# A change to a kernel

A Trainium2 kernel in Tile for eight cores. Each change is traced through the code before it is run; then its result is given, and at the end why.

## The inputs

From the reference program:

~~~python
kernel_name = 'mk_perceiver_d1_seqx_r4_394631'
~~~

The reference program's inputs, by name, type and shape, before any split over the cores:

~~~text
x: bfloat16 [128, 32, 256]
ctx_768: bfloat16 [128, 257, 192]
L0_xattn_Wq: bfloat16 [256, 512]
L0_xattn_Wk: bfloat16 [192, 512]
L0_xattn_Wv: bfloat16 [192, 512]
L0_xattn_Wo: bfloat16 [512, 256]
L0_xattn_bo: bfloat16 [256]
L0_attn_ln_g: bfloat16 [256]
L0_attn_ln_b: bfloat16 [256]
L0_attn_Wx: bfloat16 [256, 256]
L0_attn_Ww: bfloat16 [256, 256]
L0_attn_bw: bfloat16 [256]
L0_attn_Wk: bfloat16 [256, 256]
L0_attn_Wv: bfloat16 [256, 256]
L0_attn_Wr: bfloat16 [256, 256]
L0_attn_Wo: bfloat16 [256, 256]
L0_ffn_U1: bfloat16 [256, 64]
L0_ffn_V1: bfloat16 [64, 1024]
L0_ffn_b1: bfloat16 [1024]
L0_ffn_U2: bfloat16 [1024, 64]
L0_ffn_V2: bfloat16 [64, 256]
L0_ffn_b2: bfloat16 [256]
~~~

## The kernel

This version passes the check below.

~~~python
import numpy as np
import ml_dtypes
import concourse.bass as bass
from concourse import mybir
BF = mybir.dt.bfloat16
F32 = mybir.dt.float32
U32 = mybir.dt.uint32
AF = mybir.ActivationFunctionType
OP = mybir.AluOpType
EPS = 1e-5
def input_shard_spec():
    s = ("core_a", "core_b", "hbm")
    return {"x": (s, None, None), "ctx_768": (s, None, None)}
def _consts():
    ident = np.eye(128)
    mr = np.zeros((128, 256))
    mk = np.zeros((128, 256))
    sel = np.zeros((128, 256))
    for b in range(4):
        o = 32 * b
        for i in range(16):
            t = 16 + i
            c = b * 16 + i
            mr[o + 16:o + t + 1, c] = -1
            sel[o + t, c] = -1
            mk[o + i + 1:o + 16, c] = -1
        for k in range(2):
            m = 8 + 16 * k
            for i in range(8):
                c = 64 + b * 16 + k * 8 + i
                mr[o + m:o + m + i + 1, c] = -1
                sel[o + m + i, c] = -1
                s = m - 8 + i
                mk[o + s + 1:o + m, c] = -1
        for t in range(32):
            m = (t // 8) * 8 + 4
            c = 128 + b * 32 + t
            sel[o + t, c] = -1
            if t >= m:
                mr[o + m:o + t + 1, c] = -1
                mk[o + m:o + t + 1, c] = 1
            else:
                mr[o + t + 1:o + m, c] = 1
                mk[o + t + 1:o + m, c] = -1
    big = np.concatenate([mr, mk, sel], axis=1)
    selz = np.zeros((128, 8, 64))
    maskl = np.zeros((128, 4, 32))
    maskv = np.zeros((128, 8))
    for h in range(8):
        selz[64, h] = 1
        for b in range(4):
            selz[96 + h * 4 + b, h] = 1
            maskl[96 + h * 4 + b, b] = 1
            for g in range(4):
                maskv[g * 32 + h * 4 + b, h] = 1
    maskk = np.zeros((128, 4, 8, 4))
    for t in range(4):
        for half in range(2):
            maskk[64 * half:64 * half + 64, t, 2 * t + half, :] = 1
    e0 = np.zeros((128, 128))
    e0[0] = 1
    allc = np.concatenate([ident, big, selz.reshape(128, 512), maskl.reshape(128, 128), maskv,
                           maskk.reshape(128, 128), e0], axis=1).astype(ml_dtypes.bfloat16)
    dm = np.zeros((128, 2, 32), np.float32)
    for b in range(4):
        for s in range(32):
            for t in range(s, (s // 8) * 8 + 8):
                dm[32 * b + s, :, t] = 1
    return allc, dm.reshape(128, 64)
def kernel(tc, ins, outs):
    nc = tc.nc
    out = outs[0]
    allc_np, dm_np = _consts()
    allc_d = nc.inline_tensor(allc_np, name="allc_tbl")
    dm_d = nc.inline_tensor(dm_np, name="dm_tbl")
    NCC = allc_np.shape[1]
    with tc.sbuf_pool(name="w", bufs=1) as wp, tc.sbuf_pool(name="a", bufs=2) as ap, \
            tc.psum_pool(name="ps", bufs=1) as pp:
        V, S, G, T = nc.vector, nc.scalar, nc.gpsimd, nc.tensor
        def W(shape, dt, name):
            return wp.tile(shape, dt, name=name)
        def MM(shape, dt, name, tag="ma"):
            return pp.tile(shape, dt, name=name, tag=tag, bufs=2)
        S.preload_act_table_set("natural_log_exp_and_others")
        x_sb = W([128, 4, 256], BF, "x_sb")
        nc.sync.dma_start(out=x_sb[:], in_=ins["x"][:, :, :].flatten_outer_dims().rearrange("(g p) d -> p g d", p=128))
        ident = W([128, 128], BF, "ident")
        nc.scalar.dma_start(out=ident[:], in_=allc_d[:, 0:128])
        wk = W([128, 2, 512], BF, "wk")
        wq = W([128, 2, 512], BF, "wq")
        nc.sync.dma_start(out=wq[:], in_=ins["L0_xattn_Wq"][:, :].rearrange("(k p) c -> p k c", p=128))
        nc.scalar.dma_start(out=wk[:, 0, :], in_=ins["L0_xattn_Wk"][0:128, :])
        nc.scalar.dma_start(out=wk[0:64, 1, :], in_=ins["L0_xattn_Wk"][128:192, :])
        ctx = W([128, 16, 2, 256], BF, "ctx")
        cd = ins["ctx_768"]
        q2 = W([128, 16, 8, 32], BF, "q2")
        cl = W([16, 256], BF, "cl")
        V.memset(cl[:, 192:256], 0.0)
        V.memset(wk[64:128, 1, :], 0.0)
        for b0 in range(0, 16, 4):
            V.memset(ctx[:, b0:b0 + 4, :, 192:256], 1.0)
        V.memset(q2[64:128, 0:4], 0.0)
        def load_ctx(g):
            n = 2 if g == 0 else 4
            for b in range(4 * g, 4 * g + 4, n):
                for j in range(2):
                    nc.sync.dma_start(out=ctx[:, b:b + n, j, 0:192],
                                      in_=cd[b:b + n, j:256:2, :].rearrange("b p d -> p b d"))
        load_ctx(0)
        nc.scalar.dma_start(out=cl[:, 0:192], in_=cd[:, 256, :])
        tb = W([128, 904], BF, "tb")
        nc.sync.dma_start(out=tb[:], in_=allc_d[:, 896:1800])
        klbd = W([128, 4, 4, 128], BF, "klbd")
        G.memset(klbd[:, :, :, 0:96], 0.0)
        wv1 = W([128, 512], BF, "wv1")
        nc.sync.dma_start(out=wv1[:], in_=ins["L0_xattn_Wv"][0:128, :])
        wv2 = W([128, 512], BF, "wv2")
        w2x = W([128, 4, 512], BF, "w2x")
        G.memset(wv2[64:128], 0.0)
        G.memset(w2x[64:96], 0.0)
        nc.sync.dma_start(out=wv2[0:64, :], in_=ins["L0_xattn_Wv"][128:192, :])
        nc.sync.dma_start(out=w2x[0:64], in_=ins["L0_xattn_Wv"][128:192, :].unsqueeze(1).to_broadcast([64, 4, 512]))
        wo = W([128, 4, 256], BF, "wo")
        nc.sync.dma_start(out=wo[:], in_=ins["L0_xattn_Wo"][:, :].rearrange("(t p) d -> p t d", p=128))
        bo = W([128, 256], BF, "bo")
        nc.sync.dma_start(out=bo[:], in_=ins["L0_xattn_bo"][:].partition_broadcast(128))
        load_ctx(1)
        ws = {}
        def load_ws(n):
            ws[n] = W([128, 2, 256], BF, "a" + n)
            nc.sync.dma_start(out=ws[n][:], in_=ins["L0_attn_" + n][:, :].rearrange("(k p) c -> p k c", p=128))
        for n in ("Wx", "Ww", "Wr"):
            load_ws(n)
        lng = W([128, 2], BF, "lng")
        lnb = W([128, 2], BF, "lnb")
        nc.sync.dma_start(out=lng[:], in_=ins["L0_attn_ln_g"][:].rearrange("(k p) -> p k", p=128))
        nc.sync.dma_start(out=lnb[:], in_=ins["L0_attn_ln_b"][:].rearrange("(k p) -> p k", p=128))
        bw = W([128, 256], BF, "bw")
        G.memset(bw[:], 0.0)
        nc.sync.dma_start(out=bw[0:1, :], in_=ins["L0_attn_bw"][:].unsqueeze(0))
        mm_ = W([128, 768], BF, "mm_")
        load_ws("Wk")
        load_ws("Wv")
        nc.sync.dma_start(out=mm_[:], in_=allc_d[:, 128:896])
        G.memset(q2[64:128, 4:16], 0.0)
        dm = W([128, 64], F32, "dm")
        nc.sync.dma_start(out=dm[:], in_=dm_d[:, :])
        load_ws("Wo")
        load_ctx(2)
        load_ctx(3)
        u1 = W([128, 2, 128], BF, "u1")
        v1 = W([65, 1024], BF, "v1")
        u2 = W([128, 8, 128], BF, "u2")
        v2 = W([65, 256], BF, "v2")
        PT = W([65, 4, 128], BF, "PT")
        QT = W([65, 4, 128], BF, "QT")
        def load_ffn():
            G.memset(u1[:], 0.0)
            G.memset(u2[:], 0.0)
            G.memset(PT[64:65], 1.0)
            G.memset(QT[64:65], 1.0)
            nc.gpsimd.dma_start(out=u1[:, :, 0:64], in_=ins["L0_ffn_U1"][:, :].rearrange("(k p) c -> p k c", p=128))
            nc.gpsimd.dma_start(out=v1[0:64, :], in_=ins["L0_ffn_V1"][:, :])
            nc.gpsimd.dma_start(out=v1[64:65, :], in_=ins["L0_ffn_b1"][:].unsqueeze(0))
            nc.gpsimd.dma_start(out=u2[:, :, 0:64], in_=ins["L0_ffn_U2"][:, :].rearrange("(k p) c -> p k c", p=128))
            nc.gpsimd.dma_start(out=v2[0:64, :], in_=ins["L0_ffn_V2"][:, :])
            nc.gpsimd.dma_start(out=v2[64:65, :], in_=ins["L0_ffn_b2"][:].unsqueeze(0))
        mrk = mm_[:, 0:512]
        msel = mm_[:, 512:768]
        selz = tb[:, 0:512].rearrange("p (h c) -> p h c", h=8)
        maskl = tb[:, 512:640]
        maskv = tb[:, 640:648]
        maskk = tb[:, 648:776].rearrange("p (t h b) -> p t h b", t=4, h=8)
        e0 = tb[:, 776:904]
        NB = 2
        K16 = [W([128, 2, 4, 32], BF, "K16_%d" % i) for i in range(NB)]
        K80 = [W([128, 2, 4, 32], BF, "K80_%d" % i) for i in range(NB)]
        K81 = [W([128, 2, 4, 32], BF, "K81_%d" % i) for i in range(NB)]
        Ac = [W([128, 2, 2, 32], BF, "Ac_%d" % i) for i in range(NB)]
        Abd = [W([128, 2, 2, 4, 32], BF, "Abd_%d" % i) for i in range(NB)]
        def rec_zero():
          for i in range(NB):
            for z in (K16[i], K80[i], K81[i], Ac[i], Abd[i]):
                G.memset(z[:], 0.0)
        def layernorm(src, dst, pre, fold2=False):
            st = ap.tile([128, 6], F32, name=pre + "st")
            V.bn_stats(out=st[:], in_=src)
            mv = ap.tile([128, 2], F32, name=pre + "mv")
            V.bn_aggr(out=mv[:], in_=st[:])
            lv = ap.tile([128, 1], F32, name=pre + "lv")
            vv = ap.tile([128, 1], F32, name=pre + "vv")
            if fold2:
                V.tensor_scalar(vv[:], mv[:, 1:2], 1.0 + EPS, EPS * EPS, OP.mult, OP.add)
            else:
                V.tensor_scalar(vv[:], mv[:, 1:2], EPS, None, OP.add)
            S.activation(lv[:], vv[:], AF.Ln)
            rs = ap.tile([128, 1], F32, name=pre + "rs")
            S.activation(rs[:], lv[:], AF.Exp, scale=-0.5)
            V.tensor_scalar(dst, src, mv[:, 0:1], rs[:], OP.subtract, OP.mult)
        qT = W([128, 4, 512], BF, "qT")
        q1 = W([128, 16, 8, 32], BF, "q1")
        wkT = W([128, 4, 256], BF, "wkT")
        def queries(g):
            xn = ap.tile([128, 256], BF, name="xn")
            layernorm(x_sb[:, g, :], xn[:], "l1")
            xnT_ps = MM([128, 2, 128], BF, "xnT_ps")
            for k in range(2):
                T.transpose(xnT_ps[:, k, :], xn[:, k * 128:(k + 1) * 128], ident[:])
            xnT = ap.tile([128, 2, 128], BF, name="xnT")
            V.tensor_copy(xnT[:], xnT_ps[:])
            if g == 0:
                wkT_ps = MM([128, 4, 2, 128], BF, "wkT_ps", tag="st")
                for t in range(4):
                    for k in range(2):
                        T.transpose(wkT_ps[:, t, k, :], wk[:, k, t * 128:(t + 1) * 128], ident[:])
                S.copy(wkT[:], wkT_ps[:].rearrange("p t k c -> p t (k c)"))
            q_ps = MM([128, 4, 128], F32, "q_ps")
            for t in range(4):
                for k in range(2):
                    T.matmul(q_ps[:, t, :], wq[:, k, t * 128:(t + 1) * 128], xnT[:, k, :], start=(k == 0), stop=(k == 1))
            qs = qT[:, :, g * 128:(g + 1) * 128]
            S.copy(qs, q_ps[:])
            for k in range(2):
                p1 = [MM([128, 4, 128], F32, "qp%d" % half) for half in range(2)]
                for t in range(4):
                    for half in range(2):
                        r = slice(64 * half, 64 * half + 64)
                        T.matmul(p1[half][:, t, :], wkT[r, t, k * 128:(k + 1) * 128], qs[r, t, :], start=True, stop=True)
                for half in range(2):
                    n = 128 if k == 0 else 64
                    o = (q1 if k == 0 else q2)[0:n, 4 * g:4 * g + 4, half:8:2, :].rearrange("p b t s -> p t b s")
                    i_ = p1[half][0:n].rearrange("p t (b s) -> p t b s", b=4)
                    (V.tensor_copy if half == 0 else S.copy)(o, i_)
        queries(0)
        clT_ps = MM([128, 2, 16], BF, "clT_ps", tag="mr")
        for k in range(2):
            T.transpose(clT_ps[:, k, :], cl[:, k * 128:(k + 1) * 128], ident[0:16, 0:16])
        clT = W([128, 2, 16], BF, "clT")
        V.tensor_copy(clT[:], clT_ps[:])
        clTx = W([128, 2, 4, 8, 4], BF, "clTx")
        for k in range(2):
            V.tensor_copy(clTx[:, k], clT[:, k].rearrange("p (g b) -> p g b", g=4).unsqueeze(2).to_broadcast([128, 4, 8, 4]))
        kl_ps = MM([128, 4, 16], F32, "kl_ps", tag="mr")
        for t in range(4):
            for k in range(2):
                T.matmul(kl_ps[:, t, :], wk[:, k, t * 128:(t + 1) * 128], clT[:, k, :], start=(k == 0), stop=(k == 1))
        kl = W([128, 4, 16], BF, "kl")
        V.tensor_copy(kl[:], kl_ps[:])
        for g in range(4):
            V.tensor_tensor(klbd[:, g, :, 96:128].rearrange("p t (h b) -> p t h b", h=8),
                            kl[:, :, 4 * g:4 * g + 4].unsqueeze(2).to_broadcast([128, 4, 8, 4]),
                            maskk, OP.mult)
        vl_ps = MM([128, 512], F32, "vl_ps", tag="mr")
        T.matmul(vl_ps[:], clTx[:, 0].rearrange("p g h b -> p (g h b)"), wv1[:], start=True, stop=False)
        T.matmul(vl_ps[:], clTx[:, 1].rearrange("p g h b -> p (g h b)"), wv2[:], start=False, stop=True)
        vl = W([128, 512], BF, "vl")
        V.tensor_tensor(vl[:].rearrange("p (h c) -> p h c", h=8), vl_ps[:].rearrange("p (h c) -> p h c", h=8),
                        maskv.unsqueeze(2).to_broadcast([128, 8, 64]), OP.mult)
        for g in range(4):
            nc.sync.dma_start(out=w2x[96:128, g, :], in_=vl[32 * g:32 * g + 32, :])
        lngf = W([128, 2], F32, "lngf")
        lnbf = W([128, 2], F32, "lnbf")
        wzr = W([128, 2, 512], BF, "wzr")
        xb = W([128, 4, 256], F32, "xb")
        def weights():
            G.tensor_copy(lngf[:], lng[:])
            G.tensor_copy(lnbf[:], lnb[:])
            wxT_ps = MM([128, 2, 2, 128], BF, "wxT_ps", tag="mr")
            for k in range(2):
                for m in range(2):
                    T.transpose(wxT_ps[:, m, k, :], ws["Wx"][:, k, m * 128:(m + 1) * 128], ident[:])
            wxT = W([128, 2, 256], BF, "wxT")
            V.tensor_copy(wxT[:], wxT_ps[:].rearrange("p m k c -> p m (k c)"))
            wxw_ps = MM([128, 2, 256], F32, "wxw_ps", tag="mr")
            for k in range(2):
                for m in range(2):
                    T.matmul(wxw_ps[:, k, :], wxT[:, m, k * 128:(k + 1) * 128], ws["Ww"][:, m, :], start=(m == 0), stop=(m == 1))
            V.tensor_copy(wzr[:, :, 0:256], wxw_ps[:])
            G.tensor_scalar(wzr[:, :, 256:512], ws["Wr"][:], -1.0, None, OP.mult)
        every = W([128, 8, 1024], BF, "every")
        osb = W([128, 4, 256], BF, "osb")
        def attention(g, hook=None):
            G.tensor_tensor(xb[:, g, :], x_sb[:, g, :], bo[:], OP.add)
            U1 = ap.tile([128, 8, 128], BF, name="U1")
            U2 = ap.tile([128, 8, 128], BF, name="U2")
            sl = MM([128, 128], F32, "sl")
            for t in range(4):
                T.matmul(sl[:], klbd[:, g, t, :], qT[:, t, g * 128:(g + 1) * 128], start=(t == 0), stop=(t == 3))
            pl = ap.tile([128, 128], BF, name="pl")
            S.activation(pl[96:128], sl[96:128], AF.Exp, scale=0.125)
            plm = ap.tile([128, 128], BF, name="plm")
            G.tensor_tensor(plm[96:128], pl[96:128], maskl[96:128], OP.mult)
            G.tensor_copy(U2[96:128], plm[96:128].unsqueeze(1).to_broadcast([32, 8, 128]))
            for b in range(4):
                bb = 4 * g + b
                if b % 2 == 0:
                    ct_ps = pp.tile([128, 2, 2, 256], BF, name="ct_ps", tag="ct", bufs=1)
                    ctT2 = ap.tile([128, 2, 2, 256], BF, name="ctT2", bufs=3)
                    for b2 in range(2):
                        for j in range(2):
                            for k in range(2):
                                T.transpose(ct_ps[:, b2, k, j * 128:(j + 1) * 128],
                                            ctx[:, bb + b2, j, k * 128:(k + 1) * 128], ident[:])
                    V.tensor_copy(ctT2[:], ct_ps[:])
                ctT = ctT2[:, b % 2]
                st = pp.tile([128, 2, 256], F32, name="st", tag="st", bufs=2)
                for j in range(2):
                    for k in range(2):
                        T.matmul(st[:, j, :], ctT[:, k, j * 128:(j + 1) * 128],
                                 (q1 if k == 0 else q2)[:, bb].rearrange("p h s -> p (h s)"),
                                 start=(k == 0), stop=(k == 1))
                pT = ap.tile([128, 2, 256], BF, name="pT", bufs=3)
                S.activation(pT[:], st[:], AF.Exp, scale=0.125)
                u = pp.tile([128, 2, 256], F32, name="u", tag="u", bufs=1)
                for j in range(2):
                    T.matmul(u[:, 0, :], ctx[:, bb, j, 0:128], pT[:, j, :], start=(j == 0), stop=(j == 1))
                for j in range(2):
                    T.matmul(u[0:96, 1, :], ctx[:, bb, j, 128:224], pT[:, j, :], start=(j == 0), stop=(j == 1))
                V.tensor_copy(U1[:, :, b * 32:(b + 1) * 32], u[:, 0, :].rearrange("p (h s) -> p h s", h=8))
                S.copy(U2[0:96, :, b * 32:(b + 1) * 32], u[0:96, 1, :].rearrange("p (h s) -> p h s", h=8))
                if b == 0 and hook is not None:
                    hook()
            o_ps = MM([128, 4, 128], F32, "o_ps")
            z_ps = MM([128, 4, 128], F32, "z_ps")
            for t in range(4):
                for half in range(2):
                    h = 2 * t + half
                    T.matmul(z_ps[64 * half:64 * half + 64, t, :], selz[:, h, :], U2[:, h, :], start=True, stop=True)
            for t in range(4):
                for half in range(2):
                    h = 2 * t + half
                    o = o_ps[64 * half:64 * half + 64, t, :]
                    T.matmul(o, wv1[:, h * 64:(h + 1) * 64], U1[:, h, :], start=True, stop=False)
                    T.matmul(o, w2x[:, g, h * 64:(h + 1) * 64], U2[:, h, :], start=False, stop=True)
            rz = ap.tile([128, 4, 128], F32, name="rz")
            lz = ap.tile([128, 4, 128], F32, name="lz")
            S.activation(lz[:], z_ps[:], AF.Ln)
            S.activation(rz[:], lz[:], AF.Exp, scale=-1.0)
            oT = ap.tile([128, 4, 128], BF, name="oT")
            V.tensor_tensor(oT[:], o_ps[:], rz[:], OP.mult)
            y_ps = MM([128, 256], F32, "y_ps")
            for t in range(4):
                T.matmul(y_ps[:], oT[:, t, :], wo[:, t, :], start=(t == 0), stop=(t == 3))
            x1 = ap.tile([128, 256], F32, name="x1", bufs=4)
            V.tensor_tensor(x1[:], y_ps[:], xb[:, g, :], OP.add)
            return x1
        def recurrence(g, x1):
            i = g % NB
            xn2 = ap.tile([128, 256], BF, name="xn2")
            layernorm(x1[:], xn2[:], "l2", fold2=True)
            t_ps = MM([128, 2, 128], BF, "t_ps", tag="mr")
            for k in range(2):
                T.transpose(t_ps[:, k, :], xn2[:, k * 128:(k + 1) * 128], ident[:])
            xT = ap.tile([128, 2, 128], BF, name="xT")
            for k in range(2):
                V.tensor_scalar(xT[:, k, :], t_ps[:, k, :], lngf[:, k:k + 1], lnbf[:, k:k + 1], OP.mult, OP.add)
            zr_ps = MM([128, 512], F32, "zr_ps", tag="mr")
            for k in range(2):
                T.matmul(zr_ps[:], xT[:, k, :], wzr[:, k, :], start=(k == 0), stop=False)
            T.matmul(zr_ps[:, 0:256], e0, bw[:], start=False, stop=True)
            ee = ap.tile([128, 512], F32, name="ee")
            S.activation(ee[:], zr_ps[:], AF.Exp)
            V.tensor_scalar(ee[:], ee[:], 4.8e8, None, OP.min)
            ll = ap.tile([128, 512], BF, name="ll")
            S.activation(ll[:], ee[:], AF.Ln, bias=1.0)
            kv_ps = MM([128, 512], F32, "kv_ps", tag="mr")
            for c in range(2):
                for k in range(2):
                    T.matmul(kv_ps[:, c * 128:(c + 1) * 128], ws["Wk"][:, k, c * 128:(c + 1) * 128], xT[:, k, :],
                             start=(k == 0), stop=(k == 1))
            for k in range(2):
                T.matmul(kv_ps[:, 256:512], xT[:, k, :], ws["Wv"][:, k, :], start=(k == 0), stop=(k == 1))
            kv = ap.tile([128, 512], BF, name="kv")
            S.copy(kv[:], kv_ps[:])
            v = kv[:, 256:512]
            RE = ap.tile([128, 2, 512], BF, name="RE")
            for c in range(2):
                ex = MM([128, 512], F32, "ex", tag="mr")
                T.matmul(ex[:], ll[:, c * 128:(c + 1) * 128], mrk, start=True, stop=False)
                T.matmul(ex[:, 0:256], ll[:, 256 + c * 128:256 + (c + 1) * 128], msel, start=False, stop=True)
                S.activation(RE[:, c, :], ex[:], AF.Exp)
            R = RE[:, :, 0:256]
            kk = kv[:, 0:256].rearrange("p (c b s) -> p c b s", c=2, b=4)
            Kd = ap.tile([128, 2, 4, 32], BF, name="Kd")
            e8 = RE[:, :, 320:384].rearrange("p c (b k s) -> p c b k s", b=4, k=2)
            V.tensor_tensor(K16[i][:, :, :, 0:16], kk[:, :, :, 0:16],
                            RE[:, :, 256:320].rearrange("p c (b s) -> p c b s", b=4), OP.mult)
            V.tensor_tensor(K80[i][:, :, :, 0:8], kk[:, :, :, 0:8], e8[:, :, :, 0, :], OP.mult)
            V.tensor_tensor(K81[i][:, :, :, 16:24], kk[:, :, :, 16:24], e8[:, :, :, 1, :], OP.mult)
            V.tensor_tensor(Kd[:], kk, RE[:, :, 384:512].rearrange("p c (b s) -> p c b s", b=4), OP.mult)
            At = [MM([128, 2, 2, 32], F32, "At%d" % half, tag="mr") for half in range(2)]
            for b in range(4):
                for c in range(2):
                    for half in range(2):
                        r = slice(64 * half, 64 * half + 64)
                        od = At[half][32 * b:32 * b + 32, 0, c, :]
                        dd = At[half][32 * b:32 * b + 32, 1, c, :]
                        T.matmul(od[:, 16:32], K16[i][r, c, b, :], R[r, c, b * 16:b * 16 + 16], start=True, stop=False,
                                 tile_position=(64 * half, 32 * b), skip_group_check=True)
                        T.matmul(od[:, 24:32], K81[i][r, c, b, :], R[r, c, 64 + b * 16 + 8:64 + b * 16 + 16], start=False,
                                 stop=True, tile_position=(64 * half, 32 * b), skip_group_check=True)
                        T.matmul(od[:, 8:16], K80[i][r, c, b, :], R[r, c, 64 + b * 16:64 + b * 16 + 8], start=True, stop=True,
                                 tile_position=(64 * half, 32 * b), skip_group_check=True)
                        T.matmul(dd, Kd[r, c, b, :], R[r, c, 128 + b * 32:128 + b * 32 + 32], start=True, stop=True,
                                 tile_position=(64 * half, 32 * b), skip_group_check=True)
            for half in range(2):
                V.tensor_copy(Ac[i][:, half, :, 8:32], At[half][:, 0, :, 8:32])
                V.copy_predicated(Ac[i][:, half], dm[:].bitcast(U32).rearrange("p (c t) -> p c t", c=2), At[half][:, 1])
            for b in range(4):
                q = slice(32 * b, 32 * b + 32)
                V.tensor_copy(Abd[i][q, :, :, b, :], Ac[i][q])
            g_ps = MM([128, 2, 128], F32, "g_ps", tag="mr")
            for c in range(2):
                for half in range(2):
                    h = 2 * c + half
                    T.matmul(g_ps[64 * half:64 * half + 64, c, :], v[:, h * 64:(h + 1) * 64],
                             Abd[i][:, half, c].rearrange("p b t -> p (b t)"), start=True, stop=True)
            gT = ap.tile([128, 2, 128], BF, name="gT")
            S.copy(gT[:], g_ps[:])
            y_ps = MM([128, 256], F32, "y2_ps", tag="mr")
            for c in range(2):
                T.matmul(y_ps[:], gT[:, c, :], ws["Wo"][:, c, :], start=(c == 0), stop=(c == 1))
            x2 = ap.tile([128, 256], F32, name="x2", bufs=4)
            V.tensor_tensor(x2[:], y_ps[:], x1[:], OP.add)
            xn3 = ap.tile([128, 256], BF, name="xn3", bufs=4)
            layernorm(x2[:], xn3[:], "l3")
            return x2, xn3
        def rmsT(g, xn3, x3T):
            t_ps = MM([128, 2, 128], BF, "t3_ps", tag="mr")
            for k in range(2):
                T.transpose(t_ps[:, k, :], xn3[:, k * 128:(k + 1) * 128], ident[:])
            V.tensor_copy(x3T[:, :, g * 128:(g + 1) * 128], t_ps[:])
        def ffn(mid, x3T):
            p_ps = MM([128, 512], F32, "p_ps", tag="mr")
            for k in range(2):
                T.matmul(p_ps[:], u1[:, k, :], x3T[:, k, :], start=(k == 0), stop=(k == 1))
            PTf = PT[:].rearrange("p g t -> p (g t)")
            V.tensor_copy(PTf[0:64, :], p_ps[0:64, :])
            q_ps = MM([128, 512], F32, "fq_ps", tag="mr")
            for f in range(8):
                h_ps = MM([128, 512], F32, "h_ps", tag="st" if f % 2 else "ma")
                T.matmul(h_ps[:], v1[:, f * 128:(f + 1) * 128], PTf, start=True, stop=True)
                H = ap.tile([128, 512], BF, name="H", bufs=3)
                S.activation(H[:], h_ps[:], AF.Gelu_apprx_tanh)
                T.matmul(q_ps[:], u2[:, f, :], H[:], start=(f == 0), stop=(f == 7))
            V.tensor_copy(QT[0:64].rearrange("p g t -> p (g t)"), q_ps[0:64, :])
            for g in range(4):
                y_ps = MM([128, 256], F32, "y3_ps", tag="mr" if g % 2 else "ma")
                T.matmul(y_ps[:], QT[:, g, :], v2[:], start=True, stop=True)
                V.tensor_tensor(osb[:, g, :], y_ps[:], mid[g][0][:], OP.add)
        mid = []
        x3T = W([128, 2, 512], BF, "x3T")
        for g in range(4):
            def hook(g=g):
                if g == 0:
                    rec_zero()
                    weights()
                if g == 1:
                    load_ffn()
                if g < 3:
                    queries(g + 1)
            x1 = attention(g, hook)
            mid.append(recurrence(g, x1))
            rmsT(g, mid[g][1], x3T)
        ffn(mid, x3T)
        with tc.collective(replica_groups=[list(range(8))], shared_outs=[every[:]], sems=1) as cc:
            (recv,) = cc.sems
            inc = cc.remote_dma_broadcast_einops(every[:], osb[:].rearrange("p g d -> p (g d)"), remote_sem=recv,
                                                 repeat="R p f -> S p R f")
            cc.wait_inc(recv, inc, acquire=[every[:]])
        for g in range(4):
            (nc.sync if g % 2 else nc.scalar).dma_start(
                out=out[:, :, :].flatten_outer_dims().rearrange("(r g p) f -> p g r f", r=8, g=4)[:, g],
                in_=every[:, :, g * 256:(g + 1) * 256])
~~~

## The check

Each version is built for the chip and then run in the instruction-level simulator with its race detector on. The run must end, and the outputs must be finite and agree with the reference within bounds. A version can fail by a data race, a semaphore race, a deadlock, NaN or inf, wrong values, a read of memory that it has not written, or a refusal by the build. The simulator fills memory that was never written with NaN and refuses most reads of bytes that still belong to an earlier tile. Tile gives a tile its slot at its first write; tiles of one tag take their slots in the order in which the code first writes them, while other ready work may be reordered; a deadlock over slots is found when the kernel is built.

## Change 1, to the kernel above

~~~diff
--- before.py
+++ after.py
@@ -2,6 +2,7 @@
 import ml_dtypes
 import concourse.bass as bass
 from concourse import mybir
+from concourse.libnrt import PhysicalAddress, get_dma_mask_from_physical, logical_to_physical_core_id
 BF = mybir.dt.bfloat16
 F32 = mybir.dt.float32
 U32 = mybir.dt.uint32
@@ -182,20 +183,27 @@
           for i in range(NB):
             for z in (K16[i], K80[i], K81[i], Ac[i], Abd[i]):
                 G.memset(z[:], 0.0)
-        def layernorm(src, dst, pre, fold2=False):
+        mhalf = W([128, 1], F32, "mhalf")
+        G.memset(mhalf[:], -0.5)
+        def layernorm(src, dst, pre, fold2=False, pool=False):
             st = ap.tile([128, 6], F32, name=pre + "st")
             V.bn_stats(out=st[:], in_=src)
             mv = ap.tile([128, 2], F32, name=pre + "mv")
             V.bn_aggr(out=mv[:], in_=st[:])
-            lv = ap.tile([128, 1], F32, name=pre + "lv")
-            vv = ap.tile([128, 1], F32, name=pre + "vv")
-            if fold2:
-                V.tensor_scalar(vv[:], mv[:, 1:2], 1.0 + EPS, EPS * EPS, OP.mult, OP.add)
+            rs = ap.tile([128, 1], F32, name=pre + "rs")
+            if pool:
+                ve = ap.tile([128, 1], F32, name=pre + "ve")
+                V.tensor_scalar(ve[:], mv[:, 1:2], EPS, None, OP.add)
+                G.tensor_tensor(rs[:], ve[:], mhalf[:], OP.pow)
             else:
-                V.tensor_scalar(vv[:], mv[:, 1:2], EPS, None, OP.add)
-            S.activation(lv[:], vv[:], AF.Ln)
-            rs = ap.tile([128, 1], F32, name=pre + "rs")
-            S.activation(rs[:], lv[:], AF.Exp, scale=-0.5)
+                lv = ap.tile([128, 1], F32, name=pre + "lv")
+                vv = ap.tile([128, 1], F32, name=pre + "vv")
+                if fold2:
+                    V.tensor_scalar(vv[:], mv[:, 1:2], 1.0 + EPS, EPS * EPS, OP.mult, OP.add)
+                else:
+                    V.tensor_scalar(vv[:], mv[:, 1:2], EPS, None, OP.add)
+                S.activation(lv[:], vv[:], AF.Ln)
+                S.activation(rs[:], lv[:], AF.Exp, scale=-0.5)
             V.tensor_scalar(dst, src, mv[:, 0:1], rs[:], OP.subtract, OP.mult)
         qT = W([128, 4, 512], BF, "qT")
         q1 = W([128, 16, 8, 32], BF, "q1")
@@ -277,7 +285,6 @@
                     T.matmul(wxw_ps[:, k, :], wxT[:, m, k * 128:(k + 1) * 128], ws["Ww"][:, m, :], start=(m == 0), stop=(m == 1))
             V.tensor_copy(wzr[:, :, 0:256], wxw_ps[:])
             G.tensor_scalar(wzr[:, :, 256:512], ws["Wr"][:], -1.0, None, OP.mult)
-        every = W([128, 8, 1024], BF, "every")
         osb = W([128, 4, 256], BF, "osb")
         def attention(g, hook=None):
             G.tensor_tensor(xb[:, g, :], x_sb[:, g, :], bo[:], OP.add)
@@ -344,17 +351,18 @@
             x1 = ap.tile([128, 256], F32, name="x1", bufs=4)
             V.tensor_tensor(x1[:], y_ps[:], xb[:, g, :], OP.add)
             return x1
-        def recurrence(g, x1):
+        def recurrence(g, x1, hook=None):
             i = g % NB
+            tag = "mr" if g < 3 else "ma"
             xn2 = ap.tile([128, 256], BF, name="xn2")
             layernorm(x1[:], xn2[:], "l2", fold2=True)
-            t_ps = MM([128, 2, 128], BF, "t_ps", tag="mr")
+            t_ps = MM([128, 2, 128], BF, "t_ps", tag=tag)
             for k in range(2):
                 T.transpose(t_ps[:, k, :], xn2[:, k * 128:(k + 1) * 128], ident[:])
             xT = ap.tile([128, 2, 128], BF, name="xT")
             for k in range(2):
                 V.tensor_scalar(xT[:, k, :], t_ps[:, k, :], lngf[:, k:k + 1], lnbf[:, k:k + 1], OP.mult, OP.add)
-            zr_ps = MM([128, 512], F32, "zr_ps", tag="mr")
+            zr_ps = MM([128, 512], F32, "zr_ps", tag=tag)
             for k in range(2):
                 T.matmul(zr_ps[:], xT[:, k, :], wzr[:, k, :], start=(k == 0), stop=False)
             T.matmul(zr_ps[:, 0:256], e0, bw[:], start=False, stop=True)
@@ -363,7 +371,7 @@
             V.tensor_scalar(ee[:], ee[:], 4.8e8, None, OP.min)
             ll = ap.tile([128, 512], BF, name="ll")
             S.activation(ll[:], ee[:], AF.Ln, bias=1.0)
-            kv_ps = MM([128, 512], F32, "kv_ps", tag="mr")
+            kv_ps = MM([128, 512], F32, "kv_ps", tag=tag)
             for c in range(2):
                 for k in range(2):
                     T.matmul(kv_ps[:, c * 128:(c + 1) * 128], ws["Wk"][:, k, c * 128:(c + 1) * 128], xT[:, k, :],
@@ -375,10 +383,13 @@
             v = kv[:, 256:512]
             RE = ap.tile([128, 2, 512], BF, name="RE")
             for c in range(2):
-                ex = MM([128, 512], F32, "ex", tag="mr")
+                ex = MM([128, 512], F32, "ex", tag=tag)
                 T.matmul(ex[:], ll[:, c * 128:(c + 1) * 128], mrk, start=True, stop=False)
                 T.matmul(ex[:, 0:256], ll[:, 256 + c * 128:256 + (c + 1) * 128], msel, start=False, stop=True)
-                S.activation(RE[:, c, :], ex[:], AF.Exp)
+                last = S.activation(RE[:, c, :], ex[:], AF.Exp)
+            if hook is not None:
+                with tc.issue_after(last.ins):
+                    hook()
             R = RE[:, :, 0:256]
             kk = kv[:, 0:256].rearrange("p (c b s) -> p c b s", c=2, b=4)
             Kd = ap.tile([128, 2, 4, 32], BF, name="Kd")
@@ -388,7 +399,7 @@
             V.tensor_tensor(K80[i][:, :, :, 0:8], kk[:, :, :, 0:8], e8[:, :, :, 0, :], OP.mult)
             V.tensor_tensor(K81[i][:, :, :, 16:24], kk[:, :, :, 16:24], e8[:, :, :, 1, :], OP.mult)
             V.tensor_tensor(Kd[:], kk, RE[:, :, 384:512].rearrange("p c (b s) -> p c b s", b=4), OP.mult)
-            At = [MM([128, 2, 2, 32], F32, "At%d" % half, tag="mr") for half in range(2)]
+            At = [MM([128, 2, 2, 32], F32, "At%d" % half, tag=tag) for half in range(2)]
             for b in range(4):
                 for c in range(2):
                     for half in range(2):
@@ -409,43 +420,47 @@
             for b in range(4):
                 q = slice(32 * b, 32 * b + 32)
                 V.tensor_copy(Abd[i][q, :, :, b, :], Ac[i][q])
-            g_ps = MM([128, 2, 128], F32, "g_ps", tag="mr")
+            g_ps = MM([128, 2, 128], F32, "g_ps", tag=tag)
             for c in range(2):
                 for half in range(2):
                     h = 2 * c + half
                     T.matmul(g_ps[64 * half:64 * half + 64, c, :], v[:, h * 64:(h + 1) * 64],
                              Abd[i][:, half, c].rearrange("p b t -> p (b t)"), start=True, stop=True)
             gT = ap.tile([128, 2, 128], BF, name="gT")
-            S.copy(gT[:], g_ps[:])
-            y_ps = MM([128, 256], F32, "y2_ps", tag="mr")
+            (V.tensor_copy if g == 3 else S.copy)(gT[:], g_ps[:])
+            y_ps = MM([128, 256], F32, "y2_ps", tag=tag)
             for c in range(2):
                 T.matmul(y_ps[:], gT[:, c, :], ws["Wo"][:, c, :], start=(c == 0), stop=(c == 1))
             x2 = ap.tile([128, 256], F32, name="x2", bufs=4)
             V.tensor_tensor(x2[:], y_ps[:], x1[:], OP.add)
             xn3 = ap.tile([128, 256], BF, name="xn3", bufs=4)
-            layernorm(x2[:], xn3[:], "l3")
+            layernorm(x2[:], xn3[:], "l3", pool=(g == 3))
             return x2, xn3
         def rmsT(g, xn3, x3T):
-            t_ps = MM([128, 2, 128], BF, "t3_ps", tag="mr")
+            t_ps = MM([128, 2, 128], BF, "t3_ps", tag="mr" if g < 3 else "ma")
             for k in range(2):
                 T.transpose(t_ps[:, k, :], xn3[:, k * 128:(k + 1) * 128], ident[:])
             V.tensor_copy(x3T[:, :, g * 128:(g + 1) * 128], t_ps[:])
-        def ffn(mid, x3T):
-            p_ps = MM([128, 512], F32, "p_ps", tag="mr")
-            for k in range(2):
-                T.matmul(p_ps[:], u1[:, k, :], x3T[:, k, :], start=(k == 0), stop=(k == 1))
-            PTf = PT[:].rearrange("p g t -> p (g t)")
-            V.tensor_copy(PTf[0:64, :], p_ps[0:64, :])
-            q_ps = MM([128, 512], F32, "fq_ps", tag="mr")
-            for f in range(8):
-                h_ps = MM([128, 512], F32, "h_ps", tag="st" if f % 2 else "ma")
-                T.matmul(h_ps[:], v1[:, f * 128:(f + 1) * 128], PTf, start=True, stop=True)
-                H = ap.tile([128, 512], BF, name="H", bufs=3)
+        def ffn(g0, n, mid, x3T):
+            N = 128 * n
+            F = 4 // n if n < 4 else 1
+            p_ps = pp.tile([128, 512], F32, name="p_ps", tag="u", bufs=1)
+            for k in range(2):
+                T.matmul(p_ps[:, 0:N], u1[:, k, :], x3T[:, k, g0 * 128:g0 * 128 + N], start=(k == 0), stop=(k == 1))
+            PTf = PT[:, g0:g0 + n].rearrange("p g t -> p (g t)")
+            V.tensor_copy(PTf[0:64, :], p_ps[0:64, 0:N])
+            q_ps = pp.tile([128, 512], F32, name="fq_ps", tag="ct", bufs=1)
+            for f0 in range(0, 8, F):
+                h_ps = MM([128, F, N], F32, "h_ps", tag="st")
+                H = ap.tile([128, F, N], BF, name="H%d" % n, bufs=3)
+                for f in range(F):
+                    T.matmul(h_ps[:, f, :], v1[:, (f0 + f) * 128:(f0 + f + 1) * 128], PTf, start=True, stop=True)
                 S.activation(H[:], h_ps[:], AF.Gelu_apprx_tanh)
-                T.matmul(q_ps[:], u2[:, f, :], H[:], start=(f == 0), stop=(f == 7))
-            V.tensor_copy(QT[0:64].rearrange("p g t -> p (g t)"), q_ps[0:64, :])
-            for g in range(4):
-                y_ps = MM([128, 256], F32, "y3_ps", tag="mr" if g % 2 else "ma")
+                for f in range(F):
+                    T.matmul(q_ps[:, 0:N], u2[:, f0 + f, :], H[:, f, :], start=(f0 + f == 0), stop=(f0 + f == 7))
+            V.tensor_copy(QT[0:64, g0:g0 + n].rearrange("p g t -> p (g t)"), q_ps[0:64, 0:N])
+            for g in range(g0, g0 + n):
+                y_ps = MM([128, 256], F32, "y3_ps", tag="mr")
                 T.matmul(y_ps[:], QT[:, g, :], v2[:], start=True, stop=True)
                 V.tensor_tensor(osb[:, g, :], y_ps[:], mid[g][0][:], OP.add)
         mid = []
@@ -460,15 +475,28 @@
                 if g < 3:
                     queries(g + 1)
             x1 = attention(g, hook)
-            mid.append(recurrence(g, x1))
+            mid.append(recurrence(g, x1, (lambda: ffn(0, 3, mid, x3T)) if g == 3 else None))
             rmsT(g, mid[g][1], x3T)
-        ffn(mid, x3T)
-        with tc.collective(replica_groups=[list(range(8))], shared_outs=[every[:]], sems=1) as cc:
-            (recv,) = cc.sems
-            inc = cc.remote_dma_broadcast_einops(every[:], osb[:].rearrange("p g d -> p (g d)"), remote_sem=recv,
-                                                 repeat="R p f -> S p R f")
-            cc.wait_inc(recv, inc, acquire=[every[:]])
+        ffn(3, 1, mid, x3T)
+        every = W([128, 7, 1024], BF, "every")
+        with tc.collective(replica_groups=[list(range(8))], shared_outs=[every[:]], sems=4) as cc:
+            for arm in tc.SwitchCoreId([mybir.EngineType.Pool], n=128):
+                rank = arm.logical % 8
+                base = arm.logical - rank
+                phys = logical_to_physical_core_id(base)
+                if rank:
+                    pa = PhysicalAddress.from_phys(phys)
+                    for g in range(4):
+                        cc.remote_dma(every[:, rank - 1, g * 256:(g + 1) * 256], osb[:, g, :], remote_sem=cc.sems[g],
+                                      pid=pa.pnc, routing_id=pa.rid,
+                                      dma_engine_mask=get_dma_mask_from_physical(arm.pa.phys, phys))
+                else:
+                    cc.wait_entry_barrier(synchronizes=[every[:]])
+                    for g in range(4):
+                        inc = sum(bin(get_dma_mask_from_physical(logical_to_physical_core_id(base + r), phys)).count("1")
+                                  for r in range(1, 8))
+                        cc.wait_inc(cc.sems[g], inc, acquire=[every[:, :, g * 256:(g + 1) * 256]])
+        od = out[:, :, :].flatten_outer_dims().rearrange("(r g p) f -> p g r f", r=8, g=4)
         for g in range(4):
-            (nc.sync if g % 2 else nc.scalar).dma_start(
-                out=out[:, :, :].flatten_outer_dims().rearrange("(r g p) f -> p g r f", r=8, g=4)[:, g],
-                in_=every[:, :, g * 256:(g + 1) * 256])
+            nc.scalar.dma_start(out=od[:, g, 0], in_=osb[:, g, :])
+            nc.sync.dma_start(out=od[:, g, 1:8], in_=every[:, :, g * 256:(g + 1) * 256])
~~~

### Trace

1. The diff, in order.
   - An import brings in three physical-address helpers.
   - `layernorm` gains `mhalf` and a `pool` branch: `ve`, then a GpSimd `pow`.
   - `every` moves to after the second `ffn` call and shrinks to `[128, 7, 1024]`.
   - `recurrence` takes a hook and, for g = 3, uses PSUM tag "ma" instead of "mr". The g = 3 copy of `g_ps` goes to VectorE.
   - `rmsT` moves to "ma" for g = 3.
   - `ffn` takes `g0, n`, using tags "u", "ct", "st" and "mr". It is called as `ffn(0, 3)` inside recurrence 3 and as `ffn(3, 1)` afterwards.
   - The broadcast becomes a gather to rank 0 with four semaphores. The output is written as slot 0 from `osb` and slots 1..7 from `every`.

2. `layernorm` with `pool=True` is reached only by "l3" at g = 3. `V.tensor_scalar(ve[:], mv[:, 1:2], EPS, None, OP.add)` writes var + EPS, and `G.tensor_tensor(rs[:], ve[:], mhalf[:], OP.pow)` raises it to -0.5. The old path computed exp(-0.5 ln(var + EPS)), which is the same value. All operands are F32 `[128, 1]` in SBUF, so no PSUM reaches GpSimd. `mhalf` is filled by `G.memset(mhalf[:], -0.5)` before any call. Is `pow` legal for a GpSimd two-tensor op? The Trainium skill does not say, so this stays a small open risk. The "l2" calls keep `fold2` and the Ln/Exp path.

3. PSUM budget: "ma" 2, "st" 2, "mr" 2, "ct" 1 and "u" 1 make eight banks. `p_ps` and `fq_ps` are `[128, 512]` F32, which is 2048 bytes. `ct_ps` is 2·2·256·2 = 2048 bytes, so the shared slot does not grow. For n = 3, N = 384 and F = 4 // 3 = 1, so `h_ps` is 1536 bytes. For n = 1, N = 128 and F = 4, so it is 2048 bytes. Each is one bank.

4. Loops in `ffn`. With n = 3, `f0` runs 0..7 and each trip has f = 0; start falls at 0 and stop at 7. With n = 1, `f0` is 0 then 4 and f is 0..3; start is at 0 + 0 and stop at 4 + 3 = 7. The columns `v1[:, (f0+f)*128:...]` cover 0..1023. In `h_ps`, four `start=True` matmuls share one bank. The Trainium skill's PSUM page says that such a flag clears bits of the whole bank but not data, and none of these four accumulates later, so all four results survive. `q_ps` holds one open group, alone in the "ct" bank, with columns 0:N.

5. Does `ffn(0, 3)` read anything not yet produced? It reads `x3T` columns 0..383, written by `rmsT` for g = 0, 1 and 2, and `mid[0..2][0]`, appended before recurrence 3 is called. `PT[:, 0:3]` has rows 0..63 from `p_ps` and row 64 from `load_ffn`, which runs in attention 1's hook. `ffn(3, 1)` reads column block 3, after `rmsT(3)`. `x2` has four buffers, so the group tiles for all four g stay live.

6. Slots at the hook. Recurrence 3 writes "ma" in the order `t_ps`, `zr_ps`, `kv_ps`, `ex`, `ex`, then after the hook `At0`, `At1`, `g_ps`, `y2_ps`; `rmsT` for g = 3 then writes `t3_ps`. The hook uses no "ma": `p_ps` takes "u", `fq_ps` takes "ct", `h_ps` "st", and `y3_ps` "mr". The earlier owners of these are attention 3's `u`, `ct_ps` and `st`, and recurrence 2's tiles with the `t3_ps` of `rmsT` for g = 2. Every one has its readers earlier in the code. Both `At` tiles live together in two slots and release before `g_ps`. The second `p_ps` and `fq_ps` wait for the first call's copies, which need nothing from recurrence 3. No cycle is found.

7. `tc.issue_after(last.ins)`: `last` is the c = 1 Exp on ScalarE. The edge binds the hook's Gelus behind that Exp. Could the Exp depend on a Gelu? Its input is `ex`, from `ll`, from recurrence 3 alone; it does not. After the Gelus, g = 3 has no ScalarE work left except the last Gelus, because `gT` and "l3" moved to VectorE and GpSimd. The VectorE copy reads one PSUM input and writes bf16 to SBUF, which is allowed.

8. SBUF growth: "H3" is 3 · 768 bytes beside "H1" at 3 · 1024, while `every` falls by 2048. The net change is a few hundred bytes plus small padded columns; the named tiles sum far below 208 KiB. This closes.

9. The gather. For rank 3, say, the destination is `every[:, 2, g*256:(g+1)*256]`, shape `[128, 256]`, and the source is `osb[:, g, :]`, the same shape. Ranks 1..7 fill slots 0..6, disjointly. Rank 0 writes `od[:, g, 0]` from its own `osb` and `od[:, g, 1:8]` from `every[:, :, ...]`, shape `[128, 7, 256]`. Slot r − 1 lands at r, which is the right order.

10. Semaphores. Sender r increments `cc.sems[g]` on rank 0, with the engine mask `get_dma_mask_from_physical(arm.pa.phys, phys)`. The waiter sums the popcounts of the same function over `base + r` for r = 1..7, so the arguments agree. Each g has its own semaphore and waits for the full total of all seven senders, so early completions of another chunk cannot satisfy it. That fits the Trainium skill's DMA page, which warns that an intermediate count says nothing about which bytes landed. Whether a masked remote DMA posts one increment per engine lies in builder code not printed.

11. Could a sender write into rank 0's `every` too early? `every` is a fresh tile in the `bufs=1` pool with a name of its own, so no earlier tile's readers are overrun. Rank 0 calls `wait_entry_barrier(synchronizes=[every[:]])`. How `remote_dma` holds the senders is not printed. The output DMAs follow the collective, and `acquire` names all of `every` in four column blocks.

12. Ranks 1..7: does anything write their own `every`? Nothing does, since all sends target `base`. Their `nc.sync.dma_start(out=od[:, g, 1:8], in_=every...)` therefore copies never-written bytes, which are NaN, and slot 0 gets their own rows. Their `out` is not the full result. No arithmetic consumes these bytes; only a DMA moves them. If the check reads every core's `out`, this fails; if it reads the group's first core, rank 0 has everything. Only `input_shard_spec` is printed, with no line on which core's output counts. The outcome hinges on that unseen line, though the code consistently treats rank 0 as the one holder.

13. Weighing. The riskiest access is the read of `every` on ranks 1..7, which no printed line closes; on rank 0 the `cc.wait_inc(... acquire=...)` line closes it. Next come the `pow` legality and the mask count. Everything local traces clean. The forecast is a pass with rank 0's output compared; if it fails, NaN or a never-written read from the other ranks is likeliest.

Verdict before the run: it passes the check (chance of passing: 70 in 100).

### Result

The version read memory that it had not written, or went out of bounds.

~~~text
concourse.bass_interp.WorkerFailure: Worker process crashed during simulation: 2 (exit code 1), 6 (exit code 1)
Worker 2 raised RuntimeError: Attempt to read data for sbuf tensor every_1695 (id: 235) accessed memory that's uninitialized
(The other workers' errors are in this exception's `raised`, and on stderr.)
~~~

## Why change 1 failed

Another version passed the same check. Against the failing version:

~~~diff
--- before.py
+++ after.py
@@ -479,8 +479,9 @@
             rmsT(g, mid[g][1], x3T)
         ffn(3, 1, mid, x3T)
         every = W([128, 7, 1024], BF, "every")
+        od = out[:, :, :].flatten_outer_dims().rearrange("(r g p) f -> p g r f", r=8, g=4)
         with tc.collective(replica_groups=[list(range(8))], shared_outs=[every[:]], sems=4) as cc:
-            for arm in tc.SwitchCoreId([mybir.EngineType.Pool], n=128):
+            for arm in tc.SwitchCoreId([mybir.EngineType.Pool, mybir.EngineType.SP], n=128):
                 rank = arm.logical % 8
                 base = arm.logical - rank
                 phys = logical_to_physical_core_id(base)
@@ -496,7 +497,5 @@
                         inc = sum(bin(get_dma_mask_from_physical(logical_to_physical_core_id(base + r), phys)).count("1")
                                   for r in range(1, 8))
                         cc.wait_inc(cc.sems[g], inc, acquire=[every[:, :, g * 256:(g + 1) * 256]])
-        od = out[:, :, :].flatten_outer_dims().rearrange("(r g p) f -> p g r f", r=8, g=4)
-        for g in range(4):
-            nc.scalar.dma_start(out=od[:, g, 0], in_=osb[:, g, :])
-            nc.sync.dma_start(out=od[:, g, 1:8], in_=every[:, :, g * 256:(g + 1) * 256])
+                        nc.sync.dma_start(out=od[:, g, 0], in_=osb[:, g, :])
+                        nc.sync.dma_start(out=od[:, g, 1:8], in_=every[:, :, g * 256:(g + 1) * 256])
~~~

Only rank 0's `every` is ever written. In the arm for `rank` 1 to 7 the sole transfers are `cc.remote_dma(every[:, rank - 1, ...], osb[:, g, :], ...)`, addressed to `base`'s core through `pid=pa.pnc`. `cc.wait_inc(..., acquire=[...])` stands in the `else` arm alone; it declares a count for later readers and writes nothing.

After the join, all eight cores run `nc.sync.dma_start(out=od[:, g, 1:8], in_=every[:, :, g * 256:(g + 1) * 256])`. On ranks 1 to 7 that reads a tile no core has written. Worker 2 stops on `every_1695`; the message also lists worker 6, whose own error is not printed, likely the same. Padding the announced counts at the join gives those ranks no data.

The first version's `remote_dma_broadcast_einops` filled `every` on every core, which protected the same kind of read there.

The repair deletes the loop after the join and puts both output DMAs inside rank 0's arm, behind each `cc.wait_inc`; `EngineType.SP` joins the switch because `nc.sync` now issues inside it. That cures the read, since no other core reads its own `every` any more.

On a chip the seven cores would copy leftover SBUF bytes into their own `out` without any stop; rank 0's result would be unaffected. Whether those outputs count is not printed.

The trace in hindsight. Step 12 found the fault: "copies never-written bytes, which are NaN". It then assumed that a DMA which only moves the bytes is harmless unless that core's `out` is compared, and called the outcome hinged on an unseen line. The statement of the check already lists "a read of memory that it has not written" as a failure in itself, and a DMA source is a read. The printed loop after the join, with the writes confined to `cc.remote_dma` towards `base`, therefore settled the verdict. Step 13 repeated the slip by forecasting a pass.

Steps 9 and 10 are right for rank 0, the core they speak of; the waiter's total holds rank 0's reads back and supplies no bytes elsewhere. Step 6 says that the first `ffn` call's copies need nothing from recurrence 3; the copy out of `fq_ps` needs the Gelus, which `tc.issue_after` puts behind recurrence 3's last `Exp`, as step 7 says. That order makes no cycle, so the step's conclusion stands. Step 8 says `every` falls by 2048: 8·1024·2 − 7·1024·2 = 2048 bytes, correct. The `pow` and mask doubts of steps 2 and 10 stand unchanged in the passing version, so neither was a fault under this check.

To carry over. When a broadcast to all cores becomes a gather to one, check on each other core every remaining read of the receive buffer, output DMAs after the join included: a copy out of never-written SBUF fails this check whichever core's output is compared.
